# Prologue reordered: first-pair lead-in moved ahead of the adapter-table spread, with setup work redistributed across queues and engines

A Trainium2 kernel in raw Bass, reviewed for correctness before it was run.

## The reference

~~~python
import numpy as np
import jax
import jax.numpy as jnp
def _softmax(x, axis=-1):
    return jax.nn.softmax(x, axis=axis)
def _gelu(x):
    return jax.nn.gelu(x, approximate=True)
def _silu(x):
    return jax.nn.silu(x)
def _sigmoid(x):
    return jax.nn.sigmoid(x)
def _layernorm(x, axis=-1, eps=1e-05):
    m = jnp.mean(x, axis=axis, keepdims=True)
    v = jnp.var(x, axis=axis, keepdims=True)
    return (x - m) / jnp.sqrt(v + eps)
def _scatter_add(tgt, idx, src, axis=0):
    return tgt.at[idx].add(src)
def _segment_sum(src, seg, n):
    return jax.ops.segment_sum(src, seg, n)
kernel_name = 'mk_cond_resid_d2_seqx_r4_0ffcd6'
def setup_inputs(seed: int=0):
    np.random.seed(seed)
    _w = jnp.asarray
    def _rec_inputs():
        import jax
        import jax.numpy as jnp
        _rk = jax.random.key(seed)
        x = -0.000125 + 0.9999 * jax.random.normal(jax.random.fold_in(_rk, 1), (128, 64, 1024), jnp.float32)
        _lenS = 64 - jax.random.randint(jax.random.fold_in(_rk, 7), (128,), 0, max(1, 64 // 4) + 1, jnp.int32)
        _lenS2 = 64 - jax.random.randint(jax.random.fold_in(_rk, 8), (128,), 0, max(1, 64 // 4) + 1, jnp.int32)
        itok_B_3_7 = jax.random.randint(jax.random.fold_in(_rk, 11), (128,), 3, 8, jnp.int32)
        itok_B_0_15 = jax.random.randint(jax.random.fold_in(_rk, 12), (128,), 0, 16, jnp.int32)
        return (x, itok_B_3_7, itok_B_0_15)
    x, itok_B_3_7, itok_B_0_15 = _rec_inputs()
    def _L0_cond_setup():
        import jax, jax.numpy as jnp
        import numpy as np
        RANK = 16
        ALPHA = 16.0
        SCALING = ALPHA / RANK
        N_ADAPTERS = 8
        IN_F = 1024
        OUT_F = 1024
        BATCH = 4
        SEQ = 512
        key = jax.random.key(seed)
        kx, ka, kb, ki = jax.random.split(key, 4)
        x = jax.random.normal(kx, (BATCH, SEQ, IN_F), dtype=jnp.float32)
        A = jax.random.normal(ka, (N_ADAPTERS, OUT_F, RANK), dtype=jnp.float32) * 0.02
        B = jax.random.normal(kb, (N_ADAPTERS, RANK, IN_F), dtype=jnp.float32) * 0.02
        adapter_ids = jax.random.randint(ki, (BATCH,), 0, N_ADAPTERS, dtype=jnp.int32)
        return {'x': x, 'A': A, 'B': B, 'adapter_ids': adapter_ids}
    _L0_cond_all = _L0_cond_setup()
    _L0_cond_in = {k: v for k, v in _L0_cond_all.items() if k in ('A', 'B')}
    del _L0_cond_all
    def _L1_cond_setup():
        import jax, jax.numpy as jnp
        import numpy as np
        NUM_CONDITIONS = 16
        IN_CH = 64
        OUT_CH = 64
        B = 64
        T = 1024
        key = jax.random.key(seed)
        k_x, k_w, k_c = jax.random.split(key, 3)
        x = jax.random.normal(k_x, (B, IN_CH, T), dtype=jnp.float32)
        bound = float(np.sqrt(6.0 / IN_CH))
        weights = jax.random.uniform(k_w, (NUM_CONDITIONS, IN_CH, OUT_CH), dtype=jnp.float32, minval=-bound, maxval=bound)
        condition = jax.random.randint(k_c, (B,), 0, NUM_CONDITIONS, dtype=jnp.int64)
        return {'x': x, 'weights': weights, 'condition': condition}
    _L1_cond_all = _L1_cond_setup()
    _L1_cond_in = {k: v for k, v in _L1_cond_all.items() if k in ('weights',)}
    del _L1_cond_all
    return {'x': x, 'itok_B_3_7': itok_B_3_7, 'itok_B_0_15': itok_B_0_15, 'L0_cond_A': _L0_cond_in['A'], 'L0_cond_B': _L0_cond_in['B'], 'L1_cond_weights': _L1_cond_in['weights']}
def reference(x, itok_B_3_7, itok_B_0_15, L0_cond_A, L0_cond_B, L1_cond_weights):
    import jax
    import jax.numpy as jnp
    def _L0_cond_ref(x, A, B, adapter_ids):
        import jax, jax.numpy as jnp
        import numpy as np
        RANK = 16
        ALPHA = 16.0
        SCALING = ALPHA / RANK
        N_ADAPTERS = 8
        IN_F = 1024
        OUT_F = 1024
        BATCH = 4
        SEQ = 512
        B_sel = B[adapter_ids]
        A_sel = A[adapter_ids]
        Bx = jnp.einsum('bni,bri->bnr', x, B_sel)
        out = jnp.einsum('bnr,bor->bno', Bx, A_sel)
        return out * SCALING
    def _L1_cond_ref(x, weights, condition):
        import jax, jax.numpy as jnp
        import numpy as np
        NUM_CONDITIONS = 16
        IN_CH = 64
        OUT_CH = 64
        B = 64
        T = 1024
        W = weights[condition]
        return jnp.einsum('bct,bcd->bdt', x, W)
    x = x + _L0_cond_ref(x, L0_cond_A, L0_cond_B, itok_B_3_7)
    x = x + _L1_cond_ref(x, L1_cond_weights, itok_B_0_15)
    return x
_drawn_inputs = setup_inputs
def setup_inputs(seed=0):
    import zlib
    import numpy as np
    out = dict(_drawn_inputs(seed))
    spreads = {}
    factors = {}
    for name, (base, spread) in spreads.items():
        noise = np.random.default_rng([zlib.crc32(name.encode()), seed]).standard_normal(out[name].shape)
        drawn = base * np.exp(spread * noise) if base else spread * noise
        out[name] = jnp.asarray(drawn.astype(out[name].dtype))
    for name, factor in factors.items():
        out[name] = (out[name] * factor).astype(out[name].dtype)
    return out
~~~

## The kernel before

This version passed the check below.

~~~python
from contextlib import ExitStack
import concourse.bass as bass
from concourse import mybir
ALU = mybir.AluOpType
F32 = mybir.dt.float32
F32R = mybir.dt.float32r
I32 = mybir.dt.int32
P = 128
PAIR = 2
RING = 4
BANK = 512
SLOTS = 4
TILE_COLS = 32
def cond_resid_kernel(nc, x, adapter_id, mix_id, lora_a, lora_b, mix_w, ident, pair_mask, spread, low_rows, slot_part,
                      chunk_rows, out):
    batches, C, T = x.shape
    adapters, _, R = lora_a.shape
    mixes = mix_w.shape[0]
    pairs = batches // PAIR
    K = T // P
    H = T // BANK
    KH = K // H
    AH = adapters // H
    PART = P // PAIR
    assert C == PART and adapters * R == P and PAIR * SLOTS * R == P and PAIR * R == TILE_COLS
    assert pairs % RING == 0 and H == 2
    x_dram = x.rearrange("(n b) c t -> n (b c) t", b=PAIR)
    out_dram = out.rearrange("(n b) c t -> n (b c) t", b=PAIR)
    with ExitStack() as ctx:
        def sb(name, shape, dt=F32):
            return ctx.enter_context(nc.sbuf_tensor(name, shape, dt))
        def psum(name, shape):
            return ctx.enter_context(nc.psum_tensor(name, shape, F32))
        def sem(name):
            return ctx.enter_context(nc.semaphore(name))
        ids_ahead = (1, 2, 2)
        ids_top = (adapters, adapters, mixes)
        ids_raw = sb("ids_raw", [1, 2, batches], I32)
        ids = sb("ids", [1, 3, batches + 4], I32)
        identity = sb("identity", [P, P])
        pair_diag = sb("pair_diag", [P, P])
        spread_sb = sb("spread_sb", [P, P])
        low_sb = sb("low_sb", [P, 1])
        slot_sb = sb("slot_sb", [P, 2, P])
        chunk_sb = sb("chunk_sb", [P, K])
        pick_chunk = sb("pick_chunk", [P, K, 2, P], F32R)
        a_turned = sb("a_turned", [P, 2, T], F32R)
        a_rows = sb("a_rows", [P, adapters, K, R])
        b_rows = sb("b_rows", [P, T])
        b_table = sb("b_table", [P, K, adapters, R])
        a_table = sb("a_table", [P, adapters, T], F32R)
        w_full = sb("w_full", [P, mixes, C])
        x_sb = sb("x_sb", [P, RING, T])
        x_hi = sb("x_hi", [P, RING, T], F32R)
        x_lo = sb("x_lo", [P, RING, T], F32R)
        x_t = sb("x_t", [P, 2, K, P])
        b_pair = sb("b_pair", [P, 2, K, PAIR, R])
        w_pair = sb("w_pair", [P, 2, P])
        w_pair_parts = sb("w_pair_parts", [P, 2, 2, P], F32R)
        a_pair = sb("a_pair", [P, 2, T], F32R)
        bx_t = sb("bx_t", [P, P])
        bx = sb("bx", [P, P])
        v_hi = sb("v_hi", [P, P], F32R)
        v_pair = sb("v_pair", [P, 2, P], F32R)
        y_sb = sb("y_sb", [P, RING, T])
        ps_xt = psum("ps_xt", [P, 2, BANK])
        ps_out = psum("ps_out", [P, 2, H, BANK])
        ps_bx = psum("ps_bx", [P, BANK])
        ps_sv = psum("ps_sv", [P, 2, P])
        ps_s, ps_v = ps_sv[:, 0, :], ps_sv[:, 1, :]
        consts_loaded = sem("consts_loaded")
        ids_loaded = sem("ids_loaded")
        identity_loaded = sem("identity_loaded")
        ids_ready = sem("ids_ready")
        a_loaded = sem("a_loaded")
        b_loaded = sem("b_loaded")
        w_loaded = sem("w_loaded")
        zeroed = sem("zeroed")
        bt_turned = sem("bt_turned")
        bt_copied = sem("bt_copied")
        chunks_ready = sem("chunks_ready")
        at_turned = sem("at_turned")
        at_high = sem("at_high")
        at_low = sem("at_low")
        at_spread = sem("at_spread")
        at_copied = [sem("at_copied_act"), sem("at_copied_dve")]
        w_table = sem("w_table")
        x_loaded = [sem(f"x_loaded{s}") for s in range(RING)]
        xt_turned = sem("xt_turned")
        xt_copied = sem("xt_copied")
        bx_summed = sem("bx_summed")
        bx_masked = sem("bx_masked")
        bx_spread = sem("bx_spread")
        bx_copied = sem("bx_copied")
        v_made = sem("v_made")
        v_high = sem("v_high")
        v_split = sem("v_split")
        x_high = sem("x_high")
        x_low = sem("x_low")
        b_picked = sem("b_picked")
        w_picked = sem("w_picked")
        w_high = sem("w_high")
        w_split = sem("w_split")
        a_picked = sem("a_picked")
        w_used = sem("w_used")
        out_summed = sem("out_summed")
        y_copied = sem("y_copied")
        y_stored = [sem(f"y_stored{s}") for s in range(RING)]
        block = ctx.enter_context(nc.Block())
        def spread_bank(g):
            return ps_out[:, g // H % 2, g % H, :]
        def a_table_part(g):
            k, h = g // H, g % H
            return a_table[:, h * AH:(h + 1) * AH, :].rearrange("p n (o k) -> p k n o", k=K)[:, k, :, :]
        def past(eng, semaphore, count):
            if not isinstance(count, int) or count > 0:
                eng.wait_ge(semaphore, count)
        def turns(eng, step, ahead, first=1):
            def steps(turn, s):
                ids_of = {}
                def picked(user, t):
                    if user not in ids_of:
                        ids_of[user] = turn_ids(eng, user, turn, s)
                    return ids_of[user][t]
                for t in range(s, RING):
                    step(turn, t, picked)
            steps(-1, RING - ahead)
            for turn in range(first):
                steps(turn, 0)
            with eng.Fori(first, pairs // RING - 1) as turn:
                steps(turn, 0)
            steps(pairs // RING - 1, 0)
        def exists(turn, s):
            return not isinstance(turn, int) or 0 <= turn * RING + s < pairs
        def id_column(user):
            return ids_ahead[user] % 2 * PAIR
        def turn_ids(eng, user, turn, s):
            first = turn * RING + s + ids_ahead[user]
            steps = range(s, RING)
            if isinstance(turn, int):
                steps = [t for t in steps if exists(turn, t + ids_ahead[user])]
                first = turn * RING + min(steps, default=0) + ids_ahead[user]
            if not steps:
                return {}
            at = first * PAIR + id_column(user)
            _, values = nc.values_load_multi_w_load_instructions(
                ids[0:1, user, bass.ds(at, PAIR * len(steps))], engines=[eng.engine], min_val=0,
                max_val=ids_top[user] - 1, skip_runtime_bounds_check_because="the ids were clamped to the table")
            return {t: values[PAIR * i:PAIR * (i + 1)] for i, t in enumerate(steps)}
        @block.sync
        def _(sp):
            sp.dma_start(identity[:], ident).then_inc(identity_loaded, 16)
            sp.dma_start(a_rows[:].rearrange("p n k r -> p n (k r)"),
                         lora_a.rearrange("n (p k) r -> p n (k r)", k=K)).then_inc(a_loaded, 16)
            sp.dma_start(b_rows[:], lora_b.rearrange("n r i -> (n r) i")).then_inc(b_loaded, 16)
            def load(turn, s):
                if not exists(turn, s):
                    return
                n = turn * RING + s
                past(sp, xt_turned, H * (n - RING + 1))
                past(sp, x_low, n - RING + 1)
                sp.dma_start(x_sb[:, s % RING, :], x_dram[n]).then_inc(x_loaded[s % RING], 16)
            def store(turn, s):
                if not exists(turn, s):
                    return
                n = turn * RING + s
                past(sp, y_copied, H * (n + 1))
                sp.dma_start(out_dram[n], y_sb[:, s % RING, :]).then_inc(y_stored[s % RING], 16)
            def step(turn, s, _):
                load(turn, s + 3)
                store(turn, s - 1)
            turns(sp, step, 3)
            store(pairs // RING - 1, RING - 1)
            for s in range(RING):
                sp.wait_ge(y_stored[s], 16 * pairs // RING)
        @block.gpsimd
        def _(pool):
            def step(turn, s, _):
                n = turn * RING + s + 2
                if exists(turn, s + 2):
                    past(pool, x_high, n + 1)
                    past(pool, w_used, n - RING + 1)
                    q = (s + 2) % RING
                    nc.gpsimd.tensor_tensor(x_lo[:, q, :], x_sb[:, q, :], x_hi[:, q, :].bitcast(F32),
                                            ALU.subtract).then_inc(x_low, 1)
            turns(pool, step, 2)
        @block.scalar
        def _(act):
            for kind, source in enumerate((adapter_id, mix_id)):
                act.dma_start(ids_raw[0:1, kind, :], source.rearrange("(a b) -> a b", a=1)).then_inc(ids_loaded, 16)
            for dst, src in ((slot_sb, slot_part), (chunk_sb, chunk_rows), (pair_diag, pair_mask),
                             (spread_sb, spread), (low_sb, low_rows)):
                act.dma_start(dst[:], src).then_inc(consts_loaded, 16)
            for b in range(PAIR):
                act.dma_start(w_full[b * PART:(b + 1) * PART],
                              mix_w.rearrange("m c d -> c m d")).then_inc(w_loaded, 16)
            for h in range(H):
                act.wait_ge(at_turned, h + 1)
                nc.scalar.copy(a_turned[:, 0, h * BANK:(h + 1) * BANK], ps_out[:, 0, h, :]).then_inc(at_high, 1)
            for h in range(H):
                act.wait_ge(bt_turned, h + 1)
                nc.scalar.copy(b_table[:, h * KH:(h + 1) * KH].rearrange("p k n r -> p k (n r)"),
                               ps_xt[:, h, :].rearrange("p (k n) -> p k n", k=KH)).then_inc(bt_copied, 1)
            for g in range(0, H * K, 2):
                act.wait_ge(at_spread, g + 1)
                nc.scalar.copy(a_table_part(g), spread_bank(g)).then_inc(at_copied[0], 1)
            act.wait_ge(ids_ready, 3)
            act.wait_ge(w_table, PAIR)
            act.wait_ge(zeroed, 1)
            def pick_w(turn, s, picked):
                if not exists(turn, s):
                    return
                n = turn * RING + s
                chosen = picked(2, s - ids_ahead[2])
                past(act, v_made, n - 1)
                past(act, w_split, n - 1)
                for b in range(PAIR):
                    half = slice(b * PART, (b + 1) * PART)
                    last = nc.scalar.copy(w_pair[half, s % 2, half].rearrange("p (m d) -> p m d", m=1),
                                          w_full[half, bass.ds(chosen[b], 1), :])
                last.then_inc(w_picked, 1)
            def pick_b(turn, s, picked):
                if not exists(turn, s):
                    return
                n = turn * RING + s
                chosen = picked(1, s - ids_ahead[1])
                past(act, bx_summed, n - 1)
                for b in range(PAIR):
                    last = nc.scalar.copy(b_pair[:, s % 2, :, b, :].rearrange("p k (n r) -> p k n r", n=1),
                                          b_table[:, :, bass.ds(chosen[b], 1), :])
                last.then_inc(b_picked, 1)
            def copy_xt(turn, s, h):
                if not exists(turn, s):
                    return
                n = turn * RING + s
                past(act, xt_turned, H * n + h + 1)
                past(act, bx_summed, n - 1)
                nc.scalar.copy(x_t[:, s % 2, h * KH:(h + 1) * KH, :],
                               ps_xt[:, h, :].rearrange("p (k c) -> p k c", k=KH)).then_inc(xt_copied, 1)
            def copy_y(turn, s, h):
                if not exists(turn, s):
                    return
                n = turn * RING + s
                past(act, out_summed, H * n + h + 1)
                past(act, y_stored[s % RING], 16 * (turn + s // RING))
                nc.scalar.copy(y_sb[:, s % RING, h * BANK:(h + 1) * BANK],
                               ps_out[:, s % 2, h, :]).then_inc(y_copied, 1)
            def step(turn, s, picked):
                n = turn * RING + s
                copy_y(turn, s - 1, 0)
                if exists(turn, s):
                    past(act, bx_spread, n + 1)
                    past(act, v_made, n)
                    nc.scalar.copy(bx[:], ps_s).then_inc(bx_copied, 1)
                copy_xt(turn, s + 1, 0)
                copy_y(turn, s - 1, 1)
                if exists(turn, s):
                    past(act, v_made, n + 1)
                    past(act, v_split, n)
                    nc.scalar.copy(v_hi[:], ps_v).then_inc(v_high, 1)
                copy_xt(turn, s + 1, 1)
                pick_b(turn, s + 2, picked)
                pick_w(turn, s + 2, picked)
            turns(act, step, 2, first=2)
            for h in range(H):
                copy_y(pairs // RING - 1, RING - 1, h)
        @block.vector
        def _(dve):
            nc.vector.memset(w_pair[:], 0.0).then_inc(zeroed, 1)
            dve.wait_ge(consts_loaded, 5 * 16)
            for k in range(K):
                nc.vector.tensor_scalar(pick_chunk[:, k, :, :], slot_sb[:], chunk_sb[:, k:k + 1], None,
                                        ALU.mult).then_inc(chunks_ready, 1)
            for h in range(H):
                dve.wait_ge(at_high, h + 1)
                nc.vector.tensor_tensor(a_turned[:, 1, h * BANK:(h + 1) * BANK], ps_out[:, 0, h, :],
                                        a_turned[:, 0, h * BANK:(h + 1) * BANK].bitcast(F32),
                                        ALU.subtract).then_inc(at_low, 1)
            dve.wait_ge(ids_loaded, 2 * 16)
            for user in range(3):
                nc.vector.tensor_scalar(ids[0:1, user, id_column(user):id_column(user) + batches],
                                        ids_raw[0:1, user // 2, :], 0, ids_top[user] - 1,
                                        ALU.max, ALU.min).then_inc(ids_ready, 1)
            dve.wait_ge(identity_loaded, 16)
            dve.wait_ge(w_loaded, PAIR * 16)
            for b in range(PAIR):
                half = slice(b * PART, (b + 1) * PART)
                eye = identity[half, half].rearrange("p (m c) -> p m c", m=1).to_broadcast([PART, mixes, C])
                nc.vector.tensor_tensor(w_full[half], w_full[half], eye, ALU.add).then_inc(w_table, 1)
            for g in range(1, H * K, 2):
                dve.wait_ge(at_spread, g + 1)
                nc.vector.tensor_copy(a_table_part(g), spread_bank(g)).then_inc(at_copied[1], 1)
            dve.wait_ge(ids_ready, 3)
            for half in at_copied:
                dve.wait_ge(half, H * K // 2)
            def high_x(turn, s):
                if not exists(turn, s):
                    return
                n = turn * RING + s
                past(dve, x_loaded[s % RING], 16 * (turn + s // RING + 1))
                past(dve, w_used, n - RING + 1)
                nc.vector.tensor_copy(x_hi[:, s % RING, :], x_sb[:, s % RING, :]).then_inc(x_high, 1)
            def split_w(turn, s):
                if not exists(turn, s):
                    return
                n = turn * RING + s
                past(dve, w_picked, n + 1)
                past(dve, w_used, n - 1)
                hi, lo = w_pair_parts[:, s % 2, 0, :], w_pair_parts[:, s % 2, 1, :]
                nc.vector.tensor_copy(hi, w_pair[:, s % 2, :]).then_inc(w_high, 1)
                past(dve, w_high, n + 1)
                nc.vector.tensor_tensor(lo, w_pair[:, s % 2, :], hi.bitcast(F32), ALU.subtract).then_inc(w_split, 1)
            def pick_a(turn, s, picked):
                if not exists(turn, s):
                    return
                n = turn * RING + s
                chosen = picked(0, s - ids_ahead[0])
                past(dve, out_summed, H * (n - 1))
                for b in range(PAIR):
                    half = slice(b * PART, (b + 1) * PART)
                    last = nc.vector.tensor_copy(
                        a_pair[half, s % 2, :].rearrange("p (n t) -> p n t", n=1),
                        a_table[half, bass.ds(chosen[b], 1), :])
                last.then_inc(a_picked, 1)
            def split_v(turn, s):
                if not exists(turn, s):
                    return
                n = turn * RING + s
                past(dve, v_high, n + 1)
                past(dve, out_summed, H * (n - 1))
                nc.vector.scalar_tensor_tensor(out=v_pair[:, s % 2, :], in0=v_hi[:].bitcast(F32),
                                               scalar=low_sb[:, 0:1], in1=ps_v,
                                               op0=ALU.mult, op1=ALU.add).then_inc(v_split, 1)
            def mask_bx(turn, s):
                if not exists(turn, s):
                    return
                n = turn * RING + s
                past(dve, bx_summed, n + 1)
                past(dve, bx_spread, n)
                nc.vector.tensor_tensor(bx_t[:], ps_bx[:, 0:P], pair_diag[:], ALU.mult).then_inc(bx_masked, 1)
            def step(turn, s, picked):
                high_x(turn, s + 2)
                pick_a(turn, s + 1, picked)
                split_w(turn, s + 1)
                split_v(turn, s)
                mask_bx(turn, s + 1)
            turns(dve, step, 2)
        @block.tensor
        def _(pe):
            pe.wait_ge(identity_loaded, 16)
            pe.wait_ge(a_loaded, 16)
            for h in range(H):
                for n in range(AH):
                    last = nc.tensor.transpose(ps_out[:, 0, h, n * P:(n + 1) * P],
                                               a_rows[:, h * AH + n, :, :].rearrange("p k r -> p (k r)"),
                                               identity[:])
                last.then_inc(at_turned, 1)
            pe.wait_ge(b_loaded, 16)
            for h in range(H):
                for k in range(KH):
                    last = nc.tensor.transpose(ps_xt[:, h, k * P:(k + 1) * P],
                                               b_rows[:, (h * KH + k) * P:(h * KH + k + 1) * P], identity[:])
                last.then_inc(bt_turned, 1)
            pe.wait_ge(chunks_ready, K)
            pe.wait_ge(at_low, H)
            for g in range(H * K):
                k, h = g // H, g % H
                past(pe, at_copied[g % 2], g // 2 - 1)
                for part in range(2):
                    last = nc.tensor.matmul(spread_bank(g), pick_chunk[:, k, part, :],
                                            a_turned[:, part, h * BANK:(h + 1) * BANK],
                                            start=(part == 0), stop=(part == 1))
                last.then_inc(at_spread, 1)
            for half in at_copied:
                pe.wait_ge(half, H * K // 2)
            pe.wait_ge(bt_copied, H)
            def turn_x(turn, s, h):
                if not exists(turn, s):
                    return
                n = turn * RING + s
                if h == 0:
                    past(pe, x_loaded[s % RING], 16 * (turn + s // RING + 1))
                past(pe, xt_copied, H * (n - 1) + h + 1)
                for k in range(KH):
                    at = (h * KH + k) * P
                    last = nc.tensor.transpose(ps_xt[:, h, k * P:(k + 1) * P],
                                               x_sb[:, s % RING, at:at + P], identity[:])
                last.then_inc(xt_turned, 1)
            def sum_bx(turn, s, h):
                if not exists(turn, s):
                    return
                n = turn * RING + s
                if h == 0:
                    past(pe, b_picked, n + 1)
                    past(pe, bx_masked, n)
                past(pe, xt_copied, H * n + h + 1)
                for k in range(h * KH, (h + 1) * KH):
                    g = k % 4
                    last = nc.tensor.matmul(ps_bx[g * TILE_COLS:(g + 1) * TILE_COLS, 0:P],
                                            b_pair[:, s % 2, k, :, :].rearrange("p b r -> p (b r)"),
                                            x_t[:, s % 2, k, :], start=(h == 0), stop=(h == H - 1),
                                            tile_position=(0, g * TILE_COLS))
                if h == H - 1:
                    last.then_inc(bx_summed, 1)
            def spread_bx(turn, s):
                if not exists(turn, s):
                    return
                n = turn * RING + s
                past(pe, bx_masked, n + 1)
                past(pe, bx_copied, n)
                past(pe, v_split, n)
                nc.tensor.matmul(ps_s, bx_t[:], spread_sb[:], start=True, stop=True).then_inc(bx_spread, 1)
            def make_v(turn, s):
                if not exists(turn, s):
                    return
                n = turn * RING + s
                past(pe, bx_copied, n + 1)
                past(pe, w_picked, n + 1)
                nc.tensor.matmul(ps_v, bx[:], w_pair[:, s % 2, :], start=True, stop=True).then_inc(v_made, 1)
            def mix(turn, s, h):
                if not exists(turn, s):
                    return
                n = turn * RING + s
                if h == 0:
                    past(pe, w_split, n + 1)
                    past(pe, x_low, n + 1)
                past(pe, y_copied, H * (n - 2) + h + 1)
                cols = slice(h * BANK, (h + 1) * BANK)
                q = s % RING
                hi, lo = w_pair_parts[:, s % 2, 0, :], w_pair_parts[:, s % 2, 1, :]
                nc.tensor.matmul(ps_out[:, s % 2, h, :], hi, x_hi[:, q, cols], start=True, stop=False)
                nc.tensor.matmul(ps_out[:, s % 2, h, :], hi, x_lo[:, q, cols], start=False, stop=False)
                last = nc.tensor.matmul(ps_out[:, s % 2, h, :], lo, x_hi[:, q, cols], start=False, stop=False)
                if h == H - 1:
                    last.then_inc(w_used, 1)
            def add_adapter(turn, s, h):
                if not exists(turn, s):
                    return
                n = turn * RING + s
                if h == 0:
                    past(pe, v_split, n + 1)
                    past(pe, a_picked, n + 1)
                nc.tensor.matmul(ps_out[:, s % 2, h, :], v_pair[:, s % 2, :],
                                 a_pair[:, s % 2, h * BANK:(h + 1) * BANK],
                                 start=False, stop=True).then_inc(out_summed, 1)
            def step(turn, s, _):
                turn_x(turn, s + 1, 0)
                spread_bx(turn, s)
                mix(turn, s, 0)
                make_v(turn, s)
                turn_x(turn, s + 1, 1)
                mix(turn, s, 1)
                sum_bx(turn, s + 1, 0)
                sum_bx(turn, s + 1, 1)
                add_adapter(turn, s, 0)
                add_adapter(turn, s, 1)
            turns(pe, step, 1)
_INS = ["x", "itok_B_3_7", "itok_B_0_15", "L0_cond_A", "L0_cond_B", "L1_cond_weights"]
def kernel(**inputs):
    import numpy as _np
    import concourse.bacc as _bacc
    from concourse import mybir as _mybir
    from concourse.bass_utils import run_bass_kernel_spmd as _run
    named = {name: _np.ascontiguousarray(inputs[name]) for name in _INS}
    rank = named["L0_cond_A"].shape[2]
    row = _np.arange(P)
    batch_of_tile_row = row % TILE_COLS // rank
    batch_of_row = row // (P // PAIR)
    slot = row // rank % SLOTS
    named["ident"] = _np.eye(P, dtype=_np.float32)
    named["pair_mask"] = (batch_of_tile_row[:, None] == batch_of_row[None, :]).astype(_np.float32)
    named["spread"] = ((batch_of_tile_row[:, None] == batch_of_row[None, :])
                       & (row[:, None] % rank == row[None, :] % rank)).astype(_np.float32)
    named["low_rows"] = -(slot // 2)[:, None].astype(_np.float32)
    same_rank = row[:, None] % rank == row[None, :] % rank
    named["slot_part"] = _np.stack([same_rank & (slot[None, :] % 2 == part) for part in range(2)], 1).astype(_np.float32)
    named["chunk_rows"] = _np.repeat(_np.eye(P // rank, dtype=_np.float32), rank, axis=0)
    nc = _bacc.Bacc("TRN2", target_bir_lowering=False, num_devices=1)
    arrays, args = {}, []
    for name, a in named.items():
        arrays[f"in_{name}_dram"] = a
        args.append(nc.dram_tensor(f"in_{name}_dram", a.shape, _mybir.dt.from_np(a.dtype), kind="ExternalInput").ap())
    shape = named["x"].shape
    args.append(nc.dram_tensor("out_0_dram", shape, _mybir.dt.float32, kind="ExternalOutput").ap())
    cond_resid_kernel(nc, *args)
    r = _run(nc, [arrays], core_ids=[0])
    return r.results[0]["out_0_dram"]
~~~

## The change

The change shortens the start of the kernel. `turns` is split into `lead_in` and the main turns, so that the first pair's transposes, ScalarE picks and bx sum run before the long spread of the LoRA A table, instead of after it. The `w_full` loads go to the sync queue, the identity add and the `w_pair` memset go to GpSimd, and the constants needed first get their own semaphore. A small copy into `unread` makes ScalarE load its activation table early.

~~~diff
--- before.py
+++ after.py
@@ -35,8 +35,9 @@
             return ctx.enter_context(nc.semaphore(name))
         ids_ahead = (1, 2, 2)
         ids_top = (adapters, adapters, mixes)
         ids_raw = sb("ids_raw", [1, 2, batches], I32)
+        unread = sb("unread", [1, 1])
         ids = sb("ids", [1, 3, batches + 4], I32)
         identity = sb("identity", [P, P])
         pair_diag = sb("pair_diag", [P, P])
         spread_sb = sb("spread_sb", [P, P])
@@ -70,8 +71,9 @@
         ps_s, ps_v = ps_sv[:, 0, :], ps_sv[:, 1, :]
         consts_loaded = sem("consts_loaded")
         ids_loaded = sem("ids_loaded")
         identity_loaded = sem("identity_loaded")
+        slots_loaded = sem("slots_loaded")
         ids_ready = sem("ids_ready")
         a_loaded = sem("a_loaded")
         b_loaded = sem("b_loaded")
         w_loaded = sem("w_loaded")
@@ -114,23 +116,24 @@
             return a_table[:, h * AH:(h + 1) * AH, :].rearrange("p n (o k) -> p k n o", k=K)[:, k, :, :]
         def past(eng, semaphore, count):
             if not isinstance(count, int) or count > 0:
                 eng.wait_ge(semaphore, count)
-        def turns(eng, step, ahead, first=1):
-            def steps(turn, s):
-                ids_of = {}
-                def picked(user, t):
-                    if user not in ids_of:
-                        ids_of[user] = turn_ids(eng, user, turn, s)
-                    return ids_of[user][t]
-                for t in range(s, RING):
-                    step(turn, t, picked)
-            steps(-1, RING - ahead)
+        def turn_steps(eng, step, turn, s):
+            ids_of = {}
+            def picked(user, t):
+                if user not in ids_of:
+                    ids_of[user] = turn_ids(eng, user, turn, s)
+                return ids_of[user][t]
+            for t in range(s, RING):
+                step(turn, t, picked)
+        def lead_in(eng, step, ahead):
+            turn_steps(eng, step, -1, RING - ahead)
+        def turns(eng, step, first=1):
             for turn in range(first):
-                steps(turn, 0)
+                turn_steps(eng, step, turn, 0)
             with eng.Fori(first, pairs // RING - 1) as turn:
-                steps(turn, 0)
-            steps(pairs // RING - 1, 0)
+                turn_steps(eng, step, turn, 0)
+            turn_steps(eng, step, pairs // RING - 1, 0)
         def exists(turn, s):
             return not isinstance(turn, int) or 0 <= turn * RING + s < pairs
         def id_column(user):
             return ids_ahead[user] % 2 * PAIR
@@ -152,8 +155,11 @@
             sp.dma_start(identity[:], ident).then_inc(identity_loaded, 16)
             sp.dma_start(a_rows[:].rearrange("p n k r -> p n (k r)"),
                          lora_a.rearrange("n (p k) r -> p n (k r)", k=K)).then_inc(a_loaded, 16)
             sp.dma_start(b_rows[:], lora_b.rearrange("n r i -> (n r) i")).then_inc(b_loaded, 16)
+            for b in range(PAIR):
+                sp.dma_start(w_full[b * PART:(b + 1) * PART],
+                             mix_w.rearrange("m c d -> c m d")).then_inc(w_loaded, 16)
             def load(turn, s):
                 if not exists(turn, s):
                     return
                 n = turn * RING + s
@@ -168,43 +174,49 @@
                 sp.dma_start(out_dram[n], y_sb[:, s % RING, :]).then_inc(y_stored[s % RING], 16)
             def step(turn, s, _):
                 load(turn, s + 3)
                 store(turn, s - 1)
-            turns(sp, step, 3)
+            lead_in(sp, step, 3)
+            turns(sp, step)
             store(pairs // RING - 1, RING - 1)
             for s in range(RING):
                 sp.wait_ge(y_stored[s], 16 * pairs // RING)
         @block.gpsimd
         def _(pool):
+            nc.gpsimd.memset(w_pair[:], 0.0).then_inc(zeroed, 1)
+            pool.wait_ge(identity_loaded, 16)
+            pool.wait_ge(w_loaded, PAIR * 16)
+            for b in range(PAIR):
+                half = slice(b * PART, (b + 1) * PART)
+                eye = identity[half, half].rearrange("p (m c) -> p m c", m=1).to_broadcast([PART, mixes, C])
+                nc.gpsimd.tensor_tensor(w_full[half], w_full[half], eye, ALU.add).then_inc(w_table, 1)
             def step(turn, s, _):
                 n = turn * RING + s + 2
                 if exists(turn, s + 2):
                     past(pool, x_high, n + 1)
                     past(pool, w_used, n - RING + 1)
                     q = (s + 2) % RING
                     nc.gpsimd.tensor_tensor(x_lo[:, q, :], x_sb[:, q, :], x_hi[:, q, :].bitcast(F32),
                                             ALU.subtract).then_inc(x_low, 1)
-            turns(pool, step, 2)
+            lead_in(pool, step, 2)
+            turns(pool, step)
         @block.scalar
         def _(act):
+            for dst, src in ((slot_sb, slot_part), (chunk_sb, chunk_rows)):
+                act.dma_start(dst[:], src).then_inc(slots_loaded, 16)
             for kind, source in enumerate((adapter_id, mix_id)):
                 act.dma_start(ids_raw[0:1, kind, :], source.rearrange("(a b) -> a b", a=1)).then_inc(ids_loaded, 16)
-            for dst, src in ((slot_sb, slot_part), (chunk_sb, chunk_rows), (pair_diag, pair_mask),
-                             (spread_sb, spread), (low_sb, low_rows)):
+            for dst, src in ((pair_diag, pair_mask), (spread_sb, spread), (low_sb, low_rows)):
                 act.dma_start(dst[:], src).then_inc(consts_loaded, 16)
-            for b in range(PAIR):
-                act.dma_start(w_full[b * PART:(b + 1) * PART],
-                              mix_w.rearrange("m c d -> c m d")).then_inc(w_loaded, 16)
+            act.wait_ge(identity_loaded, 16)
+            nc.scalar.copy(unread[:], identity[0:1, 0:1])
             for h in range(H):
                 act.wait_ge(at_turned, h + 1)
                 nc.scalar.copy(a_turned[:, 0, h * BANK:(h + 1) * BANK], ps_out[:, 0, h, :]).then_inc(at_high, 1)
             for h in range(H):
                 act.wait_ge(bt_turned, h + 1)
                 nc.scalar.copy(b_table[:, h * KH:(h + 1) * KH].rearrange("p k n r -> p k (n r)"),
                                ps_xt[:, h, :].rearrange("p (k n) -> p k n", k=KH)).then_inc(bt_copied, 1)
-            for g in range(0, H * K, 2):
-                act.wait_ge(at_spread, g + 1)
-                nc.scalar.copy(a_table_part(g), spread_bank(g)).then_inc(at_copied[0], 1)
             act.wait_ge(ids_ready, 3)
             act.wait_ge(w_table, PAIR)
             act.wait_ge(zeroed, 1)
             def pick_w(turn, s, picked):
@@ -260,15 +272,18 @@
                     nc.scalar.copy(v_hi[:], ps_v).then_inc(v_high, 1)
                 copy_xt(turn, s + 1, 1)
                 pick_b(turn, s + 2, picked)
                 pick_w(turn, s + 2, picked)
-            turns(act, step, 2, first=2)
+            lead_in(act, step, 2)
+            for g in range(0, H * K, 2):
+                act.wait_ge(at_spread, g + 1)
+                nc.scalar.copy(a_table_part(g), spread_bank(g)).then_inc(at_copied[0], 1)
+            turns(act, step, first=2)
             for h in range(H):
                 copy_y(pairs // RING - 1, RING - 1, h)
         @block.vector
         def _(dve):
-            nc.vector.memset(w_pair[:], 0.0).then_inc(zeroed, 1)
-            dve.wait_ge(consts_loaded, 5 * 16)
+            dve.wait_ge(slots_loaded, 2 * 16)
             for k in range(K):
                 nc.vector.tensor_scalar(pick_chunk[:, k, :, :], slot_sb[:], chunk_sb[:, k:k + 1], None,
                                         ALU.mult).then_inc(chunks_ready, 1)
             for h in range(H):
@@ -280,20 +295,8 @@
             for user in range(3):
                 nc.vector.tensor_scalar(ids[0:1, user, id_column(user):id_column(user) + batches],
                                         ids_raw[0:1, user // 2, :], 0, ids_top[user] - 1,
                                         ALU.max, ALU.min).then_inc(ids_ready, 1)
-            dve.wait_ge(identity_loaded, 16)
-            dve.wait_ge(w_loaded, PAIR * 16)
-            for b in range(PAIR):
-                half = slice(b * PART, (b + 1) * PART)
-                eye = identity[half, half].rearrange("p (m c) -> p m c", m=1).to_broadcast([PART, mixes, C])
-                nc.vector.tensor_tensor(w_full[half], w_full[half], eye, ALU.add).then_inc(w_table, 1)
-            for g in range(1, H * K, 2):
-                dve.wait_ge(at_spread, g + 1)
-                nc.vector.tensor_copy(a_table_part(g), spread_bank(g)).then_inc(at_copied[1], 1)
-            dve.wait_ge(ids_ready, 3)
-            for half in at_copied:
-                dve.wait_ge(half, H * K // 2)
             def high_x(turn, s):
                 if not exists(turn, s):
                     return
                 n = turn * RING + s
@@ -313,8 +316,10 @@
             def pick_a(turn, s, picked):
                 if not exists(turn, s):
                     return
                 n = turn * RING + s
+                if isinstance(turn, int) and n == 0:
+                    dve.wait_ge(ids_ready, 3)
                 chosen = picked(0, s - ids_ahead[0])
                 past(dve, out_summed, H * (n - 1))
                 for b in range(PAIR):
                     half = slice(b * PART, (b + 1) * PART)
@@ -334,18 +339,29 @@
             def mask_bx(turn, s):
                 if not exists(turn, s):
                     return
                 n = turn * RING + s
+                if isinstance(turn, int) and n == 0:
+                    dve.wait_ge(consts_loaded, 3 * 16)
                 past(dve, bx_summed, n + 1)
                 past(dve, bx_spread, n)
                 nc.vector.tensor_tensor(bx_t[:], ps_bx[:, 0:P], pair_diag[:], ALU.mult).then_inc(bx_masked, 1)
             def step(turn, s, picked):
-                high_x(turn, s + 2)
+                if not isinstance(turn, int) or turn >= 0:
+                    high_x(turn, s + 2)
                 pick_a(turn, s + 1, picked)
                 split_w(turn, s + 1)
                 split_v(turn, s)
                 mask_bx(turn, s + 1)
-            turns(dve, step, 2)
+            for s in range(2):
+                high_x(0, s)
+            for g in range(1, H * K, 2):
+                dve.wait_ge(at_spread, g + 1)
+                nc.vector.tensor_copy(a_table_part(g), spread_bank(g)).then_inc(at_copied[1], 1)
+            for half in at_copied:
+                dve.wait_ge(half, H * K // 2)
+            lead_in(dve, step, 1)
+            turns(dve, step)
         @block.tensor
         def _(pe):
             pe.wait_ge(identity_loaded, 16)
             pe.wait_ge(a_loaded, 16)
@@ -360,20 +376,8 @@
                 for k in range(KH):
                     last = nc.tensor.transpose(ps_xt[:, h, k * P:(k + 1) * P],
                                                b_rows[:, (h * KH + k) * P:(h * KH + k + 1) * P], identity[:])
                 last.then_inc(bt_turned, 1)
-            pe.wait_ge(chunks_ready, K)
-            pe.wait_ge(at_low, H)
-            for g in range(H * K):
-                k, h = g // H, g % H
-                past(pe, at_copied[g % 2], g // 2 - 1)
-                for part in range(2):
-                    last = nc.tensor.matmul(spread_bank(g), pick_chunk[:, k, part, :],
-                                            a_turned[:, part, h * BANK:(h + 1) * BANK],
-                                            start=(part == 0), stop=(part == 1))
-                last.then_inc(at_spread, 1)
-            for half in at_copied:
-                pe.wait_ge(half, H * K // 2)
             pe.wait_ge(bt_copied, H)
             def turn_x(turn, s, h):
                 if not exists(turn, s):
                     return
@@ -453,9 +457,22 @@
                 sum_bx(turn, s + 1, 0)
                 sum_bx(turn, s + 1, 1)
                 add_adapter(turn, s, 0)
                 add_adapter(turn, s, 1)
-            turns(pe, step, 1)
+            lead_in(pe, step, 1)
+            pe.wait_ge(chunks_ready, K)
+            pe.wait_ge(at_low, H)
+            for g in range(H * K):
+                k, h = g // H, g % H
+                past(pe, at_copied[g % 2], g // 2 - 1)
+                for part in range(2):
+                    last = nc.tensor.matmul(spread_bank(g), pick_chunk[:, k, part, :],
+                                            a_turned[:, part, h * BANK:(h + 1) * BANK],
+                                            start=(part == 0), stop=(part == 1))
+                last.then_inc(at_spread, 1)
+            for half in at_copied:
+                pe.wait_ge(half, H * K // 2)
+            turns(pe, step)
 _INS = ["x", "itok_B_3_7", "itok_B_0_15", "L0_cond_A", "L0_cond_B", "L1_cond_weights"]
 def kernel(**inputs):
     import numpy as _np
     import concourse.bacc as _bacc
~~~

## The check

The check is the build for the chip, then a run in the instruction-level simulator with its race detector on. The run must end, and the outputs must be finite and agree with the reference within bounds. The ways it can end:

A. it passes
B. a data race: two accesses to the same memory (SBUF, PSUM or DRAM) that nothing orders, a PSUM bank conflict among them
C. a semaphore race: a wait that different increments can meet, or an increment or clear that is not ordered with a wait and can change what the wait sees
D. deadlock or hang: instructions wait on each other for ever, whether the build finds the cycle, the simulator stops, or the run times out
E. NaN or inf turns up in an output or on the way
F. wrong values: finite, but they differ from the reference by more than the check allows
G. a read of memory that was never written or still holds another tile's data, or an access out of bounds
H. the build refuses the kernel: no space, an operand or instruction that the hardware rules do not allow, or a check of the builder such as low-precision accumulation
I. the chip stops the program with an error

## The review, before the run

**New order per engine**
- PE: A and B transposes, `pe.wait_ge(bt_copied, H)`, lead-in for pair 0, spread loop, turns.
- ACT: `a_turned` copies, `b_table` copies, three waits, lead-in, even spread copies, turns.
- DVE: `pick_chunk`, `at_low`, ids, `high_x(0, 0)` and `high_x(0, 1)`, odd spread copies, lead-in, turns.

**Deadlock: none found**
- PE's lead-in needs `x_loaded[0]`, `b_picked` 1 and `xt_copied` 1 and 2. ACT supplies the last two in its own lead-in, before its spread copies.
- ACT needs `ids_ready` 3, which DVE raises before its spread copies, and `w_table` 2 and `zeroed` 1, which Pool raises from loads alone.
- PE's spread needs `chunks_ready` 8 and `at_low` 2, both early on DVE.
- `at_copied` reaches 8 on each semaphore, which matches `H * K // 2`.

**Semaphore counts: safe**
- `slots_loaded` is 2×16, `consts_loaded` 3×16, and `w_loaded` 2×16. Each wait asks for the full sum.
- In DVE's lead-in with ahead 1, `step(-1, 3)` gives `pick_a`, `split_w` and `mask_bx` n = 0. `high_x` 0 and 1 are issued by hand, and `step(0, 0)` continues at n = 2, so none is doubled or lost.

**Constants: safe**
- `mask_bx` at n = 0 waits for 48 before it reads `pair_diag`.
- `split_v` follows on DVE, so `low_sb` is covered.
- PE reads `spread_sb` only after `bx_masked`, so it is covered transitively.

**PSUM: safe**
- The lead-in reuses `ps_xt` after `bt_copied` 2.
- Spread g = 0 overwrites the A transposes after `at_low` 2.
- `mix` starts after both `at_copied` waits.

**w_pair and w_full: safe**
- ACT waits for `zeroed` and `w_table`. PE and DVE follow through `w_picked`.
- GpSimd touches only SBUF, and both inputs of each add start on the same partition.

**ids and a_table on DVE: safe**
- DVE waits on its own `ids_ready` before the register load, and on its own `at_copied[1]` before `pick_a`.

**b_table on ACT: least trusted**
- ACT writes it with the two copies that end in `.then_inc(bt_copied, 1)`. ACT reads it back in `pick_b` through `b_table[:, :, bass.ds(chosen[b], 1), :]`.
- Before the change, the even spread copies stood between the two. PE's g = 4 waited for `at_copied[0]` ≥ 1, and ACT then waited for `at_spread` ≥ 5. That proved an ACT instruction later than the `b_table` copies had completed, so the read was ordered by accident.
- Now ACT goes from the `b_table` copies to `ids_ready`, `w_table` and `zeroed`. Of the increments on ACT's copies, `ids_ready` follows only `at_high`, which precedes the `b_table` copies. The other two come from Pool and involve no ACT work.
- `lead_in(act, step, 2)` starts with `step(-1, 2)`, whose first real work is `pick_b(-1, 4)`, n = 0. Its guard `past(act, bx_summed, n - 1)` has count −1 and emits nothing.
- Only PE waits for `bt_copied`. ACT learns of that at `xt_turned` 1 in `step(-1, 3)`, so n = 1 is ordered and n = 0 is not.
- Program order on one engine does not make a read after a write safe. The Trainium skill's "VectorE: DVE Perf Modes" reports stale same-engine reads without a semaphore, a ScalarE case included.
- The kernel follows this rule elsewhere, for example `past(dve, w_high, n + 1)` between two DVE instructions.
- The missing line is `act.wait_ge(bt_copied, H)` before ACT's lead-in.
- The remaining doubt is whether the detector asks for a semaphore between two ScalarE instructions. In time, the `w_table` wait probably lets the copies land, so the values would likely be right.

**Other points**
- `unread` is written once and never read.
- SBUF use is roughly 150 KiB per partition.
- Arithmetic is unchanged.

Chances: A 29, B 61, C 2, D 3, E 1, F 1, G 1, H 2, I 0.

Forecast: B

## The result

The version failed with a data race.

~~~text
RaceCondition: Serialization hazard (Pool instruction with Q7 core 4 writing SBUF partitions 64-79 then Pool instruction with Q7 core 0 writing SBUF partitions 64-79): the earlier instruction is Pool instruction #5 and engine Pool is only synchronized with Pool instructions through #4 when the current instruction issues; two Q7 cores both reading, or both writing, the same 16 SBUF partitions at the same time can corrupt data and hang the Pool engine (seen on trn2 hardware). Make the Pool engine wait for the earlier instruction's completion before it issues the current one.
Earlier instruction:
I-178 :  PL Memset out=[dt.float32@w_pair_set:[[256, 128], [1, 256]]] mode=Const constant=0  update:S[zeroed]++1
Current instruction:
I-182 :  PL TensorTensor out=[dt.float32@w_full_set+65536:[[1024, 64], [1, 1024]]] in=[dt.float32@w_full_set+65536:[[1024, 64], [1, 1024]], dt.float32@identity_set+8256:[[128, 64], [0, 16], [1, 64]]] op=AluOpType.add  update:S[w_table]++1
~~~

## The repair

A later version passed the same check. Against the failing version:

~~~diff
--- before.py
+++ after.py
@@ -183,11 +183,13 @@
         @block.gpsimd
         def _(pool):
             nc.gpsimd.memset(w_pair[:], 0.0).then_inc(zeroed, 1)
+            pool.wait_ge(zeroed, 1)
             pool.wait_ge(identity_loaded, 16)
             pool.wait_ge(w_loaded, PAIR * 16)
             for b in range(PAIR):
                 half = slice(b * PART, (b + 1) * PART)
                 eye = identity[half, half].rearrange("p (m c) -> p m c", m=1).to_broadcast([PART, mixes, C])
+                past(pool, w_table, b)
                 nc.gpsimd.tensor_tensor(w_full[half], w_full[half], eye, ALU.add).then_inc(w_table, 1)
             def step(turn, s, _):
                 n = turn * RING + s + 2
@@ -197,6 +199,7 @@
                     q = (s + 2) % RING
                     nc.gpsimd.tensor_tensor(x_lo[:, q, :], x_sb[:, q, :], x_hi[:, q, :].bitcast(F32),
                                             ALU.subtract).then_inc(x_low, 1)
+            pool.wait_ge(w_table, PAIR)
             lead_in(pool, step, 2)
             turns(pool, step)
         @block.scalar
@@ -218,6 +221,7 @@
                                ps_xt[:, h, :].rearrange("p (k n) -> p k n", k=KH)).then_inc(bt_copied, 1)
             act.wait_ge(ids_ready, 3)
             act.wait_ge(w_table, PAIR)
+            act.wait_ge(bt_copied, H)
             act.wait_ge(zeroed, 1)
             def pick_w(turn, s, picked):
                 if not exists(turn, s):
~~~

## Which parts matter

Each of these was run through the same check:

- the repair without its part at lines 186 to 186 (from `pool.wait_ge(identity_loaded, 16)`) of the failing version: passed the check
- the repair without its part at lines 191 to 191 (from `nc.gpsimd.tensor_tensor(w_full[half], w_full[half], eye, ALU.add).then`) of the failing version: passed the check
- only the part of the repair at lines 186 to 186 (from `pool.wait_ge(identity_loaded, 16)`) of the failing version: failed with a data race ("RaceCondition: Serialization hazard (Pool instruction with Q7 core 0 reading SBUF partitions 64-79 then Pool instruction with Q7 core 4 reading SBUF partitions 64-79): the earlier instruction is Pool instruction #8 and engine Pool is only synchronized with Pool instructions through #5 when the current instruction issues; two Q7 cores both reading, or both writing, the same 16 SBUF partitions at the same time can corrupt data and hang the Pool engine (seen on trn2 hardware). Make the Pool engine wait for the earlier instruction's completion before it issu")
- only the part of the repair at lines 191 to 191 (from `nc.gpsimd.tensor_tensor(w_full[half], w_full[half], eye, ALU.add).then`) of the failing version: failed with a data race ("RaceCondition: Serialization hazard (Pool instruction with Q7 core 0 reading SBUF partitions 64-79 then Pool instruction with Q7 core 4 reading SBUF partitions 64-79): the earlier instruction is Pool instruction #8 and engine Pool is only synchronized with Pool instructions through #7 when the current instruction issues; two Q7 cores both reading, or both writing, the same 16 SBUF partitions at the same time can corrupt data and hang the Pool engine (seen on trn2 hardware). Make the Pool engine wait for the earlier instruction's completion before it issu")
- the repair without its part at lines 200 to 200 (from `lead_in(pool, step, 2)`) of the failing version: failed with a data race ("RaceCondition: Serialization hazard (Pool instruction with Q7 core 0 reading SBUF partitions 64-79 then Pool instruction with Q7 core 4 reading SBUF partitions 64-79): the earlier instruction is Pool instruction #8 and engine Pool is only synchronized with Pool instructions through #7 when the current instruction issues; two Q7 cores both reading, or both writing, the same 16 SBUF partitions at the same time can corrupt data and hang the Pool engine (seen on trn2 hardware). Make the Pool engine wait for the earlier instruction's completion before it issu")
- the repair without its part at lines 221 to 221 (from `act.wait_ge(zeroed, 1)`) of the failing version: failed with a data race ("RaceCondition: Single-core race (core 0) / READ(b_table) without proper synchronization with prior op WRITE(b_table) which is Activation instruction #11, but this READ is only synchronized with Activation instructions through #10. / Prior Instruction I-257 : ACT TensorCopy wait:S[bt_turned]>=1 out=[dt.float32@b_table_set:[[1024, 128], [1, 512]]] in=[dt.float32@ps_xt_set:[[1024, 128], [1, 512]]]  update:S[bt_copied]++1")

## Why

**The first failure.** The change moves the `w_pair` memset and the two identity adds from VectorE to GpSimd. On Pool they now stand in this order:

- `nc.gpsimd.memset(w_pair[:], 0.0)`, on 128 partitions from partition 0;
- waits on `identity_loaded` and `w_loaded`;
- `nc.gpsimd.tensor_tensor(w_full[half], w_full[half], eye, ALU.add)` for b = 0, on partitions 0–63;
- the same add for b = 1, on partitions 64–127.

The tool names the memset as the earlier instruction. The current one writes at `w_full_set+65536`. With rows of 1024 elements that is 65536 / 1024 = partition 64, so it is the add of b = 1.

In the memset, Q7 core 4 writes partitions 64–79. In the b = 1 add, core 0 writes them. By these core numbers, the cores are dealt out from each instruction's start partition. `w_pair` and `w_full` are different bytes, so the clash is over partitions, not over a shared tensor.

The waits on `identity_loaded` and `w_loaded` count DMA completions. They say nothing about the memset, so Pool is "only synchronized with Pool instructions through #4" while the memset is #5.

The b = 0 add is not named. It starts at partition 0, so its cores 0–3 sit where the memset had them. The two adds share no partitions.

**A second fault of the same kind.** After the b = 1 add, Pool reaches the `x_lo` subtraction on all 128 partitions. Its guards, `x_high` and `w_used`, do not prove that the add has finished. With the wait before `lead_in(pool, step, 2)` left out, the run fails. Core 0 reads partitions 64–79 in instruction #8, then core 4 reads the same ones. That message prints no instructions, but the core numbers fit the b = 1 add followed by `x_lo`.

**A third fault, on ScalarE.** The lead-in now stands ahead of the even spread copies. `pick_b` for n = 0 reads `b_table` with no wait on `bt_copied`. With only `act.wait_ge(bt_copied, H)` left out, the run reports a READ(b_table) race. The prior write waits for `bt_turned` ≥ 1, so it is the h = 0 copy.

**What the repair's parts do.**

- `pool.wait_ge(zeroed, 1)` and `past(pool, w_table, b)` are interchangeable here. Leaving out either one alone passes. The second emits nothing at b = 0. At b = 1 it waits for the first add, which follows the memset on Pool, and the checker accepts that as covering the memset.
- Either of those two alone removes the printed message, and the run then stops at the second Pool hazard.
- `pool.wait_ge(w_table, PAIR)` is needed for that second hazard.
- `act.wait_ge(bt_copied, H)` is needed for `b_table`.

The smallest sets shown to pass are therefore three lines: one of the first two, plus the last two. Leaving out both of the first two was not run.

These waits order the instructions by their own completion increments, which is what the message asks for, so they cure the faults. The rest of the reordering stays in the passing version: the moved loads, `slots_loaded`, `unread`, the split of `turns` and the new place of the spread.

**Not settled.** The runs do not show whether outputs would have been wrong, since the check stops at the race. They also do not show that the old spread copies were what had ordered `b_table`.

## On a chip

Yes, the Pool fault can do harm: the tool message says that two Q7 cores writing, or reading, the same 16 partitions at once can corrupt data and hang the Pool engine, as seen on trn2, and the Trainium skill's "GPSIMD Engine Reference" says consecutive Pool instructions are no barrier between cores. The `b_table` read could return stale data, since the "VectorE: DVE Perf Modes" page of the Trainium skill measured stale same-engine reads between consecutive instructions, on VectorE and for a ScalarE accumulator output; it gives no measurement for ScalarE copies such as these. Nothing shown tells how often either overlap would happen with this kernel's timing.

## The review in hindsight

The letter was right, but the first fault was not the one named.

The step that went wrong is "**w_pair and w_full: safe**", closed with "GpSimd touches only SBUF, and both inputs of each add start on the same partition." It checked other engines' use of the two tensors and the operands inside one instruction. It never paired consecutive Pool instructions with each other.

The code showed the place. Pool's instructions went from start partition 0 to 64 and back to 0: the memset, then `half = slice(b * PART, (b + 1) * PART)`, then `x_lo` on all partitions. No Pool wait among them was on a semaphore that Pool itself raises. That consecutive Pool instructions are no barrier between the cores could be known beforehand. That the cores are dealt out from the start partition can be seen only in the tool message, which puts core 0 on partitions 64–79.

The review's own candidate, `b_table` on ACT, was a real race. It proposed `act.wait_ge(bt_copied, H)`, which is a line of the repair, and the run without that line fails exactly there. That also settles its stated doubt: the detector does ask for a semaphore between two ScalarE instructions.

## What to carry to other kernels

When work moves to GpSimd, list its instructions in order with their start partitions and counts. Where the start changes, the partitions overlap and both instructions read or both write them, look for an explicit drain or a wait on a semaphore that the earlier Pool instruction, or a Pool compute instruction after it, raises; a wait on a DMA that does not itself depend on that instruction does not count, and different tensors do not help.
When a prologue is reordered, recheck every same-engine write and later read, because removing work from between them can remove the only wait that ordered them.
After finding one race, keep looking: this change held at least three, and each failing run here reported one.
